# A change to a kernel

A Trainium2 kernel in raw Bass. Each change is traced through the code before it is run; then its result is given, and at the end why.

## The kernel

This version passes the check below. Parts that the changes do not touch are left out, as marked.

~~~python
from contextlib import ExitStack
import numpy as np
import concourse.bass as bass
from concourse import mybir
F32 = mybir.dt.float32
F16 = mybir.dt.float16
ACT = mybir.ActivationFunctionType
ALU = mybir.AluOpType
AX_X = mybir.AxisListType.X
WIN = 7
N = WIN * WIN
SHIFT = 3
HEADS = 8
D = 8
C = HEADS * D
HID = 4 * C
PAIRS = 4
W0 = 64
R = W0 + N
RM = R + 8
T = PAIRS * 2 * N
UP = 2 * PAIRS
UT = 2 * T
HT = UT // 2
HK = HEADS * N
SPAN = 2 * WIN - 1
KEYS = N - 1
BIAS = 2 * KEYS
HALF = KEYS // 2
VC = 2 * D + 2
EPS = 1e-5
U = 8
NVEC = 23 + SPAN
NWT = 896
RING = 4
LAG = 4
FIRST = 7
def swin_block(nc, x, c_vec, c_weights, c_projb, c_keys, c_diag, c_shift, out):
    NSB = x.shape[0]
    ctx = ExitStack()
    with ctx:
        def sb(name, shape, dt=F32):
            return ctx.enter_context(nc.sbuf_tensor(name, shape, dt))
        def ps(name, shape):
            return ctx.enter_context(nc.psum_tensor(name, shape, F32))
        def sem(name):
            return ctx.enter_context(nc.semaphore(name))
# ... lines 48 to 52 left out
        n1w, n1b, n2w, n2b, fc2b, lopart, cpbb1 = (vec[:, n:n + 1] for n in range(7))
# ... lines 54 to 71 left out
        bias_t = sb("bias_t", [BIAS, HEADS, N])
        bias_hi = sb("bias_hi", [BIAS, HEADS, N], F16)
        bias_rows = sb("bias_rows", [BIAS, HEADS, N], F16)
        xin = [sb(f"xin{r}", [R, UP, C]) for r in range(RING)]
        xres = [sb(f"xres{r}", [R, UP, C]) for r in range(RING)]
        sum1 = sb("sum1", [R, UP])
        y0 = sb("y0", [R, UP, C])
        sq1 = sb("sq1", [R, UP, C])
        ss1 = sb("ss1", [R, UP])
        veps1 = sb("veps1", [R, UP])
# ... lines 82 to 84 left out
        hl = sb("hl", [128, 2, 2, 2, T // 2], F16)
        qp = [[sb(f"qp{n}{b}", [128, HEADS, T], F16) for b in range(2)] for n in range(2)]
        kp = [[sb(f"kp{n}{b}", [128, HEADS, T], F16) for b in range(2)] for n in range(2)]
# ... lines 88 to 100 left out
        z1 = sb("z1", [R, UP, C])
# ... lines 102 to 105 left out
        spread = nc.dram_tensor("spread", [HEADS, KEYS, N], F32, kind="Internal").ap()
        S = ps("S", [128, 512])
        ST = ps("ST", [128, 2, 512])
        O = ps("O", [128, 512])
        M = ps("M", [128, 4, 512])
# ... lines 111 to 124 left out
        c_rows_in = sem("c_rows_in")
        c_bias = sem("c_bias")
        c_q = [[sem(f"c_q{n}{b}") for b in range(2)] for n in range(2)]
        s_x = [sem(f"s_x{r}") for r in range(RING)]
        s_sum1 = sem("s_sum1")
        s_y0 = sem("s_y0")
        s_sq1 = sem("s_sq1")
        s_ss1 = sem("s_ss1")
        s_ve1 = sem("s_ve1")
        s_rs1 = sem("s_rs1")
        s_y1 = sem("s_y1")
# ... lines 136 to 140 left out
        s_lo = sem("s_lo")
        s_q = [[sem(f"s_q{n}{b}") for b in range(2)] for n in range(2)]
# ... lines 143 to 163 left out
        s_zTp = sem("s_zTp")
        s_zT = sem("s_zT")
        s_f = sem("s_f")
        s_g = sem("s_g")
# ... lines 168 to 172 left out
        ZEROED = RING + 2
        BLANK = 4
        VALUES = 3 * RING
        C_EXP, C_BASE, C_HID = 2, 10, 19
        def on_chip(u):
            return not isinstance(u, int) or 0 <= u < NSB
        def later(u, k=1):
            return not isinstance(u, int) or u >= k
        def rounds(eng, body):
            for i in range(-3, FIRST):
                body(i, i % 4)
            last = FIRST + 4 * ((NSB - 3 - FIRST) // 4)
            with eng.Fori(FIRST, last - 3, 4) as i:
                for t in range(4):
                    body(i + t, (FIRST + t) % 4)
            for i in range(last, NSB + 4):
                body(i, i % 4)
        def at_unit(i, k, back):
            return i + (k - back) // U, (k - back) % U
        def loaded(u, r):
            return 8 * u + 32 - 8 * (r % RING)
        block = ctx.enter_context(nc.Block())
        @block.sync
        def _(sp):
            sp.dma_start(vec[:], c_vec).then_inc(c_vec_in, 16)
            def held(value):
                return value if isinstance(value, int) else sp.snap(value)
            def load(u, r):
                src, used = [x[u, w] for w in range(2)], held(u - RING + 1)
                if later(u, RING):
                    sp.wait_ge(s_xres, used)
                else:
                    sp.wait_ge(c_zero, u + 1)
                for w in range(2):
                    sp.dma_start(xin[r % RING][W0 * w:W0 * w + N], src[w]).then_inc(s_x[r % RING], 16)
            def store(u, r):
                dst, made = [out[u, w] for w in range(2)], held(u + 1)
                sp.wait_ge(s_res, made)
                for w in range(2):
                    sp.dma_start(dst[w], res[r % 2][W0 * w:W0 * w + N].rearrange("n (a c) -> n a c", c=C)
                                 ).then_inc(s_out[r % 2], 16)
            def load_weights():
                sp.dma_start(weights[:], c_weights).then_inc(c_weights_in, 16)
            def load_constants():
                for dst, src in ((diag, c_diag), (shiftw, c_shift), (projb, c_projb)):
                    sp.dma_start(dst[:], src).then_inc(c_const_in, 16)
            def load_keys(n):
                for b in range(2):
                    sp.dma_start(kp[n][b][0:BIAS], c_keys).then_inc(c_keys_in[n][b], 16)
            def spread_bias():
                sp.wait_ge(c_heads, 3)
                for half in range(2):
                    sp.dma_start(spread[:, HALF * half:HALF * half + HALF], heads[W0 * half:W0 * half + HEADS]
                                 ).then_inc(c_spread, 16)
                sp.wait_ge(c_spread, 32)
                for half in range(2):
                    sp.dma_start(bias_t[KEYS * half:KEYS * half + KEYS], spread.rearrange("h k q -> k h q")
                                 ).then_inc(c_rows_in, 16)
            def spread_parts(u, r, b):
                if b == 0:
                    made, read = held(u + 1), held(U * u - U)
                    sp.wait_ge(s_lo, made)
                    if later(u, 2):
                        sp.wait_ge(s_sh, read)
                q, k = qp[r % 2][b], kp[r % 2][b]
                for qk, dst, order in ((0, q, (0, 1, 0, 1)), (1, k, (0, 1, 1, 0))):
                    for n, s in enumerate(order):
                        part = hl[C * qk:C * qk + C, s, b].rearrange("m a t -> m (a t)")
                        sp.dma_start(dst[BIAS + D * n:BIAS + D * n + D], part).then_inc(s_q[r % 2][b], 16)
            def body(i, m):
                a, n, g = i + 1, i + 3, i - 4
                if on_chip(n):
                    load(n, m + 3)
                if isinstance(i, int) and i == -3:
                    load_weights()
                if isinstance(i, int) and i == -2:
                    load_constants()
                    load_keys(0)
                    spread_bias()
                if on_chip(g):
                    store(g, m)
                if on_chip(a):
                    spread_parts(a, m + 1, 0)
                    spread_parts(a, m + 1, 1)
                if isinstance(i, int) and i == -1:
                    load_keys(1)
            rounds(sp, body)
            for r in range(2):
                sp.wait_ge(s_out[r], 16 * NSB)
        @block.gpsimd
        def _(pool):
# ... lines 264 to 267 left out
            def power_of_distance():
                pool.wait_ge(c_chain, C_BASE)
                nc.gpsimd.tensor_tensor(tab[:, 3, :], tab[:, 2, :], tab[:, 7, :], ALU.pow).then_inc(c_pool, 1)
            def blank_values(r):
                nc.gpsimd.memset(vx[r][:], 0.0).then_inc(c_values, 1)
                pool.wait_ge(c_values, 3 * r + 1)
                nc.gpsimd.memset(vx[r][0:N, :, :, 2 * D:2 * D + 1], 1.0).then_inc(c_values, 1)
                nc.gpsimd.memset(vx[r][W0:W0 + N, :, :, 2 * D + 1:2 * D + 2], 1.0).then_inc(c_values, 1)
                pool.wait_ge(c_values, 3 * r + 3)
            pool.wait_ge(c_zero, ZEROED)
            blank_values(0)
            blank_values(1)
            power_of_distance()
            def shift_rows(u, j):
                g = U * u + j
                pool.wait_ge(s_nm, g + 1)
                if later(u) or j >= LAG:
                    pool.wait_ge(s_sh, g + 1 - LAG)
                nc.gpsimd.tensor_tensor(nmd[j % LAG][:], diag[:], nm[j % LAG][:].unsqueeze(2).broadcast_to([RM, 2 * 4, N]),
                                        ALU.mult).then_inc(s_nmd, 1)
            def ln1_rstd(u):
                pool.wait_ge(s_ve1, u + 1)
                if later(u):
                    pool.wait_ge(s_y1, u)
                nc.gpsimd.tensor_tensor(rstd1[:], veps1[:], mhalf[:], ALU.pow).then_inc(s_rs1, 1)
            def ln1_rows(u):
                pool.wait_ge(s_rs1, u + 1)
                if later(u):
                    pool.wait_ge(s_yTp, u)
                nc.gpsimd.tensor_tensor(y1[:], y0[:], rstd1[:].unsqueeze(2).broadcast_to([R, UP, C]),
                                        ALU.mult).then_inc(s_y1, 1)
            def keep_residual(u, r):
                pool.wait_ge(s_x[r % RING], loaded(u, r))
                if later(u, RING):
                    pool.wait_ge(s_res, u - RING + 1)
                nc.gpsimd.tensor_tensor(xres[r % RING][:], xin[r % RING][:], projb[:].unsqueeze(1).broadcast_to([R, UP, C]),
                                        ALU.add).then_inc(s_xres, 1)
            def ln2_rstd(u):
                pool.wait_ge(s_ve2, u + 1)
                if later(u):
                    pool.wait_ge(s_z1, u)
                nc.gpsimd.tensor_tensor(rstd2[:], veps2[:], mhalf[:], ALU.pow).then_inc(s_rs2, 1)
            def ln2_rows(u):
                pool.wait_ge(s_rs2, u + 1)
                if later(u):
                    pool.wait_ge(s_zTp, u)
                nc.gpsimd.tensor_tensor(z1[:], z0[:], rstd2[:].unsqueeze(2).broadcast_to([R, UP, C]),
                                        ALU.mult).then_inc(s_z1, 1)
            def body(i, m):
                f, n, d = i + 2, i + 3, i - 2
                if isinstance(i, int) and i == 0:
                    blank_values(2)
                    blank_values(3)
                    pool.wait_ge(c_const_in, 48)
                for k in range(U):
                    if k == 0 and on_chip(i):
                        keep_residual(i, m)
                    if on_chip(i):
                        shift_rows(i, k)
                    if k == 1 and on_chip(f):
                        ln1_rows(f)
                    if k == 4 and on_chip(d):
                        ln2_rstd(d)
                        ln2_rows(d)
                    if k == 7 and on_chip(n):
                        ln1_rstd(n)
            rounds(pool, body)
        @block.scalar
        def _(act):
            act.wait_ge(c_vec_in, 16)
            act.wait_ge(c_chain, C_EXP)
            nc.scalar.activation(st[:, 1, :], st[:, 0, :], ACT.Exp, scale=-1.0).then_inc(c_act, 1)
            act.wait_ge(c_act, 1)
            nc.scalar.activation(st[:, 2, 0:3], st[:, 1, 0:3], ACT.Ln, bias=1.0).then_inc(c_act, 1)
            def place_bias(n, b):
                act.wait_ge(c_bias, 1)
                nc.scalar.activation(qp[n][b][0:BIAS].rearrange("p h (w q) -> p h w q", q=N),
                                     bias_rows[:].unsqueeze(2).broadcast_to([BIAS, HEADS, 8, N]), ACT.Copy).then_inc(c_q[n][b], 1)
            def square1(u):
                act.wait_ge(s_y0, u + 1)
                if later(u):
                    act.wait_ge(s_ss1, u)
                nc.scalar.activation(sq1[:], y0[:], ACT.Square).then_inc(s_sq1, 1)
            def high_parts(u, r):
                act.wait_ge(s_qk, u + 1)
                if later(u):
                    for b in range(2):
                        act.wait_ge(s_q[(r + 1) % 2][b], 64 * u + 64 - 64 * ((r + 1) % 2))
                nc.scalar.activation(hl[:, 0].rearrange("m b a t -> m a b t"),
                                     M[:, 0:2, 0:HT].rearrange("m a (b t) -> m a b t", b=2), ACT.Copy).then_inc(s_hi, 1)
            def place_v(u, r):
                act.wait_ge(s_vp, u + 1)
                if not later(u, RING):
                    act.wait_ge(c_values, 3 * u + 3)
                dst = vx[r % RING][:].rearrange("n s h f -> n (s h) f")
                for e in range(2):
                    rows = slice(W0 * e, W0 * e + N)
                    nc.scalar.activation(dst[rows, :, D * e:D * e + D],
                                         M[rows, 2, :].rearrange("n (s d) -> n s d", d=D),
                                         ACT.Copy).then_inc(s_vx, 1)
# ... lines 368 to 374 left out
            def evac_oT(u):
                act.wait_ge(s_oTp, u + 1)
                if later(u):
                    act.wait_ge(s_pj, u)
                nc.scalar.activation(oT[:], M[:, 3, :].rearrange("c (p r) -> c p r", p=4)[:, :, 0:R], ACT.Copy).then_inc(s_oT, 1)
            def square2(u):
                act.wait_ge(s_z0, u + 1)
                if later(u):
                    act.wait_ge(s_ss2, u)
                nc.scalar.activation(sq2[:], z0[:], ACT.Square).then_inc(s_sq2, 1)
            def gelu(u, c):
                act.wait_ge(s_f, 2 * u + 1 + c)
                if c == 0 and later(u):
                    act.wait_ge(s_m, u)
                nc.scalar.activation(gl[:, c], M[:, 2 * c:2 * c + 2, 0:HT], ACT.Gelu,
                                     bias=b1[:, c:c + 1]).then_inc(s_g, 1)
            def evac_m(u):
                act.wait_ge(s_m, u + 1)
                if later(u):
                    act.wait_ge(s_mo, u)
                nc.scalar.activation(mT[:, :, 0:N], M[:, 2, 0:HT].rearrange("c (w n) -> c w n", n=N),
                                     ACT.Identity, bias=fc2b[:, 0:1]).then_inc(s_mT, 1)
            def body(i, m):
                a, n, c, d, e = i + 1, i + 3, i - 1, i - 2, i - 3
                if isinstance(i, int) and i == 0:
                    place_bias(0, 1)
                    act.wait_ge(c_zero, ZEROED)
                for k in range(U):
                    if isinstance(i, int) and i == 0 and k in (5, 7):
                        place_bias(1, k // 7)
                    if k == 0 and on_chip(a):
                        high_parts(a, m + 1)
                    if k == 1 and on_chip(a):
                        place_v(a, m + 1)
                    u, j = at_unit(i, k, 2)
                    if on_chip(u):
                        exp(u, j)
                    if k == 0 and on_chip(d):
                        square2(d)
                    if k == 2 and on_chip(e):
                        gelu(e, 0)
                        gelu(e, 1)
                    if k == 3 and on_chip(n):
                        square1(n)
                    if k == 4 and on_chip(c):
                        evac_oT(c)
                    if k == 5 and on_chip(e):
                        evac_m(e)
            rounds(act, body)
        @block.vector
        def _(dve):
            steps = [0]
            def then(ins):
                steps[0] += 1
                ins.then_inc(c_chain, 1)
                dve.wait_ge(c_chain, steps[0])
            V = nc.vector
            V.memset(S[:], -1.0).then_inc(c_blank, 1)
            V.memset(ST[:], 0.0).then_inc(c_blank, 1)
            V.memset(O[:], 1.0).then_inc(c_blank, 1)
            V.memset(M[:], 0.0).then_inc(c_blank, 1)
            dve.wait_ge(c_vec_in, 16)
            then(V.scalar_tensor_tensor(st[:, 0, 0:3], scal[:, 0:3], -1.0, scal[:, 0:3], ALU.mult, ALU.max))
            then(V.tensor_scalar(st[:, 0, 3:4], scal[:, 3:4], 1.0, None, ALU.mult))
            then(V.tensor_scalar(st[:, 3, 0:3], scal[:, 0:3], 0.0, None, ALU.max))
            dve.wait_ge(c_act, 1)
            then(V.tensor_scalar(st[:, 4, 0:1], st[:, 1, 3:4], 1.0, None, ALU.add))
            then(V.reciprocal(st[:, 5, 0:1], st[:, 4, 0:1]))
            then(V.tensor_scalar(tab[:, 7, :], line, 0.0, st[:, 5, 0:1], ALU.mult, ALU.add))
            dve.wait_ge(c_act, 2)
            then(V.tensor_tensor(st[:, 6, 0:3], st[:, 3, 0:3], st[:, 2, 0:3], ALU.add))
            then(V.tensor_scalar(tab[:, 0, :], line, st[:, 6, 0:1], None, ALU.mult))
            then(V.scalar_tensor_tensor(tab[:, 1, :], tab[:, 0, :], -1.0, tab[:, 0, :], ALU.mult, ALU.max))
            then(V.tensor_scalar(tab[:, 2, :], tab[:, 1, :], st[:, 6, 1:2], 1e-6, ALU.mult, ALU.add))
            then(V.reciprocal(st[:, 7, 0:1], st[:, 6, 2:3]))
            then(V.tensor_scalar(tab[:, 4, :], tab[:, 0, :], 0.0, None, ALU.is_lt))
            then(V.tensor_scalar(tab[:, 5, :], tab[:, 0, :], 0.0, None, ALU.is_gt))
            then(V.tensor_tensor(tab[:, 6, :], tab[:, 5, :], tab[:, 4, :], ALU.subtract))
            dve.wait_ge(c_pool, 1)
            then(V.scalar_tensor_tensor(tab[:, 1, :], tab[:, 3, :], st[:, 7, 0:1], tab[:, 6, :], ALU.mult, ALU.mult))
            then(V.tensor_scalar(sides[:, 0, :], tab[:, 1, :], cpbw1[:, 0:1], None, ALU.mult))
            then(V.tensor_scalar(sides[:, 1, :], tab[:, 1, :], cpbw1[:, 1:2], cpbb1, ALU.mult, ALU.add))
            then(V.tensor_tensor(hidden[:], sides[:, 0, :].unsqueeze(2).broadcast_to([128, SPAN, SPAN]),
                                 sides[:, 1, :].unsqueeze(1).broadcast_to([128, SPAN, SPAN]), ALU.add))
            then(V.tensor_scalar(hidden[:], hidden[:], 0.0, None, ALU.max))
            dve.wait_ge(c_weights_in, 16)
            V.tensor_scalar(wqk[:, 0:C], wqk[:, 0:C], float(D) ** -0.5, None, ALU.mult).then_inc(c_scaled, 1)
            def gather_heads():
                dve.wait_ge(c_tb, 1)
                then(V.tensor_copy(first[:], S[0:W0 + HEADS, 0:N]))
                for src, lo, hi in ((S[0:W0 + HEADS, N:10 * N], 0, 9), (ST[0:W0 + HEADS, 0, 0:10 * N], 9, 19),
                                    (ST[0:W0 + HEADS, 1, 0:5 * N], 19, 24)):
                    part = V.tensor_tensor(heads[:, lo:hi, :], src.rearrange("h (k q) -> h k q", q=N),
                                           first[:].unsqueeze(1).broadcast_to([W0 + HEADS, hi - lo, N]), ALU.subtract)
                    part.then_inc(c_heads, 1)
            def place_bias(n, b):
                dve.wait_ge(c_rows_in, 32)
                then(V.tensor_copy(bias_hi[:], bias_t[:]))
                V.scalar_tensor_tensor(bias_rows[:], bias_hi[:], lopart[0:BIAS], bias_t[:], ALU.mult, ALU.add).then_inc(c_bias, 1)
                dve.wait_ge(c_bias, 1)
                V.tensor_copy(qp[n][b][0:BIAS].rearrange("p h (w q) -> p h w q", q=N),
                              bias_rows[:].unsqueeze(2).broadcast_to([BIAS, HEADS, 8, N])).then_inc(c_q[n][b], 1)
            def ln1_sum(u, r):
                dve.wait_ge(s_x[r % RING], loaded(u, r))
                V.tensor_reduce(sum1[:], xin[r % RING][:], AX_X, ALU.add).then_inc(s_sum1, 1)
            def ln1_center(u, r):
                dve.wait_ge(s_sum1, u + 1)
                if later(u):
                    dve.wait_ge(s_y1, u)
                    dve.wait_ge(s_sq1, u)
                V.scalar_tensor_tensor(y0[:], sum1[:].unsqueeze(2).broadcast_to([R, UP, C]), -1.0 / C, xin[r % RING][:],
                                       ALU.mult, ALU.add).then_inc(s_y0, 1)
            def ln1_var(u):
                dve.wait_ge(s_sq1, u + 1)
                V.tensor_reduce(ss1[:], sq1[:], AX_X, ALU.add).then_inc(s_ss1, 1)
                dve.wait_ge(s_ss1, u + 1)
                if later(u):
                    dve.wait_ge(s_rs1, u)
                V.tensor_scalar(veps1[:], ss1[:], 1.0 / C, EPS, ALU.mult, ALU.add).then_inc(s_ve1, 1)
            def evac_yT(u):
                dve.wait_ge(s_yTp, u + 1)
                if later(u):
                    dve.wait_ge(s_vp, u)
                V.tensor_scalar(yT[:].rearrange("c (p w n) -> c p w n", p=4, w=2),
                                M[:, 1, :].rearrange("c (p w n) -> c p w n", w=2, n=W0)[:, :, :, 0:N], n1w[:, 0:1], n1b[:, 0:1], ALU.mult, ALU.add).then_inc(s_yT, 1)
            def low_parts(u):
                dve.wait_ge(s_hi, u + 1)
                V.tensor_tensor(hl[:, 1].rearrange("m b a t -> m a b t"),
                                M[:, 0:2, 0:HT].rearrange("m a (b t) -> m a b t", b=2),
                                hl[:, 0].rearrange("m b a t -> m a b t"), ALU.subtract).then_inc(s_lo, 1)
            def neg_max(u, j):
                g = U * u + j
                dve.wait_ge(s_sc, g + 1)
                if later(u) or j >= LAG:
                    dve.wait_ge(s_nmd, g + 1 - LAG)
                V.tensor_reduce(nm[j % LAG][:], S[0:RM, 0:HK].rearrange("q (h n) -> q h n", n=N),
                                AX_X, ALU.max, negate=True).then_inc(s_nm, 1)
            def normalise(u, b):
                dve.wait_ge(s_pv, U * u + 4 * b + 4)
                o = O[0:R, 0:PAIRS * 4 * VC].rearrange("r (a f) -> r a f", f=VC)
                V.reciprocal(rec[:], o[:, :, 2 * D:VC]).then_inc(s_rec, 1)
                dve.wait_ge(s_rec, 2 * u + b + 1)
                if b == 0 and later(u):
                    dve.wait_ge(s_oTp, u)
                V.tensor_tensor(on[:, PAIRS * b:PAIRS * b + PAIRS, :].rearrange("r p (h e d) -> r (p h) e d", e=2, d=D),
                                o[:, :, 0:2 * D].rearrange("r a (e d) -> r a e d", d=D),
                                rec[:].unsqueeze(3).broadcast_to([R, 4 * PAIRS, 2, D]), ALU.mult).then_inc(s_on, 1)
            def add_attention(u, r):
                dve.wait_ge(s_pj, u + 1)
                dve.wait_ge(s_xres, u + 1)
                held = xres[r % RING][:].rearrange("r (p h) c -> r p h c", h=2)
                V.tensor_tensor(held, M[0:R, 0, :].rearrange("r (p h c) -> r p h c", h=2, c=C), held,
                                ALU.add).then_inc(s_att, 1)
            def ln2_sum(u, r):
                dve.wait_ge(s_att, u + 1)
                V.tensor_reduce(sum2[:], xres[r % RING][:], AX_X, ALU.add).then_inc(s_sum2, 1)
            def ln2_center(u, r):
                dve.wait_ge(s_sum2, u + 1)
                if later(u):
                    dve.wait_ge(s_z1, u)
                    dve.wait_ge(s_sq2, u)
                V.scalar_tensor_tensor(z0[:], sum2[:].unsqueeze(2).broadcast_to([R, UP, C]), -1.0 / C, xres[r % RING][:],
                                       ALU.mult, ALU.add).then_inc(s_z0, 1)
            def ln2_var(u):
                dve.wait_ge(s_sq2, u + 1)
                V.tensor_reduce(ss2[:], sq2[:], AX_X, ALU.add).then_inc(s_ss2, 1)
                dve.wait_ge(s_ss2, u + 1)
                if later(u):
                    dve.wait_ge(s_rs2, u)
                V.tensor_scalar(veps2[:], ss2[:], 1.0 / C, EPS, ALU.mult, ALU.add).then_inc(s_ve2, 1)
            def evac_zT(u):
                dve.wait_ge(s_zTp, u + 1)
                if later(u):
                    dve.wait_ge(s_f, 2 * u)
                V.tensor_scalar(zT[:].rearrange("c (p w n) -> c p w n", p=4, w=2),
                                M[:, 2, :].rearrange("c (p w n) -> c p w n", w=2, n=W0)[:, :, :, 0:N], n2w[:, 0:1], n2b[:, 0:1], ALU.mult, ALU.add).then_inc(s_zT, 1)
            def result(u, r):
                dve.wait_ge(s_mo, u + 1)
                if later(u, 2):
                    dve.wait_ge(s_out[r % 2], 16 * u - 16 * (r % 2))
                V.tensor_tensor(res[r % 2][:], M[0:R, 3, :], xres[r % RING][:].rearrange("r p c -> r (p c)"),
                                ALU.add).then_inc(s_res, 1)
            def body(i, m):
                a, f, n, c, d, e, g = i + 1, i + 2, i + 3, i - 1, i - 2, i - 3, i - 4
                if isinstance(i, int) and i == -2:
                    gather_heads()
                if isinstance(i, int) and i == 0:
                    place_bias(0, 0)
                for k in range(U):
                    if k == 0:
                        if on_chip(d):
                            ln2_sum(d, m + 2)
                        if on_chip(e):
                            evac_zT(e)
                        if on_chip(c):
                            normalise(c, 0)
                    if k == 4 and on_chip(c):
                        normalise(c, 1)
                    if on_chip(i):
                        neg_max(i, k)
                    if k == 0:
                        if on_chip(g):
                            result(g, m)
                        if on_chip(d):
                            ln2_center(d, m + 2)
                    if k == 1:
                        if on_chip(a):
                            low_parts(a)
                        if on_chip(d):
                            ln2_var(d)
                    if k == 2 and on_chip(n):
                        ln1_sum(n, m + 3)
                    if k == 3 and on_chip(n):
                        ln1_center(n, m + 3)
                    if k == 4 and on_chip(f):
                        evac_yT(f)
                    if k == 5 and on_chip(n):
                        ln1_var(n)
                    if k == 6 and on_chip(c):
                        add_attention(c, m + 3)
            rounds(dve, body)
        @block.tensor
        def _(pe):
            MM = nc.tensor.matmul
            pe.wait_ge(c_vec_in, 16)
            pe.wait_ge(c_blank, BLANK)
            def keep_running(n):
                zeros = mT[:].rearrange("c w n -> c (w n)")
                for _ in range(n):
                    MM(M[W0:W0 + N, 3, 0:HT], zeros[:, 0:N], zeros[:, 0:HT],
                       start=True, stop=True, tile_position=(0, W0))
# ... lines 606 to 608 left out
            for n in range(HALF + 1):
                for half in range(2):
                    kr, kc = divmod(HALF * half + n if n else 0, WIN)
                    dst = S[:] if n < 10 else ST[:, n // 10 - 1, :]
                    mm = MM(dst[W0 * half:W0 * half + HEADS, N * (n % 10):N * (n % 10) + N], cpbw2,
                            hidden[:, kr:kr + WIN, kc:kc + WIN], start=True, stop=True, tile_position=(0, W0 * half))
            mm.then_inc(c_tb, 1)
            def span(j):
                return T // 2 * (j % 2) + 2 * N * ((j % 4) // 2)
            def variant(r, j):
                return 2 * (r % 4 == 3 and j >= 4) + (j % 4 == 3)
            def scores(u, r, j):
                b = j // 4
                if later(u) or j >= 1:
                    pe.wait_ge(s_nm, U * u + j)
                if j % 4 == 0:
                    pe.wait_ge(s_q[r % 2][b], 128 * (u // 2) + 128)
                    if not later(u, 2):
                        pe.wait_ge(c_q[u % 2][b], 1)
                        pe.wait_ge(c_keys_in[u % 2][b], 16)
                q, key, v = qp[r % 2][b], kp[r % 2][b], variant(r, j)
                for w in range(2):
                    t = slice(span(j) + N * w, span(j) + N * w + N)
                    for hp in range(4):
                        for e in range(2):
                            mm = MM(S[W0 * e:W0 * e + N, N * (4 * w + hp):N * (4 * w + hp + 1)], q[:, 2 * hp + e, t],
                                    key[:, 2 * hp + e, t], start=(w == 0 and hp == 0), stop=(v == 0), skip_group_check=True)
                first = 0 if v >= 2 else 4
                for e in range(2 if v else 0):
                    mm = MM(S[W0 * e:W0 * e + N, N * first:HK], shiftw[:, v, 2, :],
                            diag[:, first:8, :].rearrange("r h n -> r (h n)"), start=False, stop=True, skip_group_check=True)
                mm.then_inc(s_sc, 1)
# ... lines 641 to 650 left out
            def shift(u, r, j):
                pe.wait_ge(s_nmd, U * u + j + 1)
                for e in range(2):
                    mm = MM(ST[W0 * e:W0 * e + N, j % 2, 0:HK], shiftw[:, variant(r, j), e, :],
                            nmd[j % LAG][:].rearrange("r h n -> r (h n)"), start=False, stop=True, skip_group_check=True)
                mm.then_inc(s_sh, 1)
            def times_v(u, r, j):
                p = j % 4
                pe.wait_ge(s_e, U * u + j + 1)
                if j == 0:
                    pe.wait_ge(s_vx, 2 * u + 2)
                if p == 0 and (later(u) or j == 4):
                    pe.wait_ge(s_on, 2 * u + j // 4)
                window = 8 * (j // 4) + 4 * ((j % 4) // 2) + j % 2
                for hp in range(4):
                    for w in range(2):
                        mm = MM(O[W0 * w:W0 * w + N, (4 * p + hp) * VC:(4 * p + hp + 1) * VC],
                                pT[j % LAG][:, w, hp, :], vx[r % RING][:, window + 2 * w, hp, :],
                                start=True, stop=True, tile_position=(0, W0 * w))
                mm.then_inc(s_pv, 1)
            def turn_tokens(bank, src, sem_out):
                tokens = src[:].rearrange("r p c -> r (p c)")
                for q in range(4):
                    mm = nc.tensor.transpose(M[:, bank, 2 * W0 * q:2 * W0 * q + R], tokens[:, 2 * C * q:2 * C * q + 2 * C],
                                             ident[0:R, 0:R])
                mm.then_inc(sem_out, 1)
# ... lines 677 to 691 left out
            def room_for_v(u, e, g):
                if on_chip(e):
                    pe.wait_ge(s_zT, e + 1)
                elif later(u):
                    pe.wait_ge(s_vx, 2 * u)
# ... lines 697 to 700 left out
                    for e in range(2):
                        mm = MM(M[W0 * e:W0 * e + N, 2, C * s:C * s + C], yT[:, N * s:N * s + N], wv[:, e, :],
                                start=True, stop=True, tile_position=(0, W0 * e))
                mm.then_inc(s_vp, 1)
            def turn_o(u, e, a):
                pe.wait_ge(s_on, 2 * u + 2)
                if not on_chip(e):
                    pe.wait_ge(s_vx, 2 * a + 2)
                turn_tokens(3, on, s_oTp)
            def project_out(u, f):
                pe.wait_ge(s_oT, u + 1)
                if on_chip(f):
                    pe.wait_ge(s_yT, f + 1)
                for q in range(4):
                    for w in range(2):
                        mm = MM(M[W0 * w:W0 * w + N, 0, 2 * C * q:2 * C * q + 2 * C], oT[:, q, W0 * w:W0 * w + N], wproj,
                                start=True, stop=True, tile_position=(0, W0 * w))
                mm.then_inc(s_pj, 1)
            def turn_z(u, e, a):
                pe.wait_ge(s_z1, u + 1)
                if on_chip(e):
                    pe.wait_ge(s_mT, e + 1)
                else:
                    pe.wait_ge(s_vx, 2 * a + 2)
                turn_tokens(2, z1, s_zTp)
            def fc1(u, c):
                for h in range(2):
                    rows = slice(C * h, C * h + C)
                    mm = MM(M[:, 2 * c + h, 0:HT], w1[rows, 128 * c:128 * c + 128], zT[rows, :], start=True, stop=True)
                mm.then_inc(s_f, 1)
            def fc1_low(u, a, d):
                pe.wait_ge(s_zT, u + 1)
                if on_chip(a):
                    pe.wait_ge(s_lo, a + 1)
                elif on_chip(d):
                    pe.wait_ge(s_att, d + 1)
                fc1(u, 0)
            def fc1_high(u, a, g):
                if on_chip(a):
                    pe.wait_ge(s_vx, 2 * a + 2)
                elif on_chip(g):
                    pe.wait_ge(s_res, g + 1)
                fc1(u, 1)
            def fc2(u):
                pe.wait_ge(s_g, 2 * u + 2)
                for c in range(2):
                    for h in range(2):
                        mm = MM(M[C * h:C * h + C, 2, 0:HT], w2[:, c, :], gl[:, c, h, :],
                                start=(c == 0), stop=(c == 1), tile_position=(0, C * h), skip_group_check=True)
                mm.then_inc(s_m, 1)
            def turn_back(u):
                pe.wait_ge(s_mT, u + 1)
                src = mT[:].rearrange("c w n -> c (w n)")
# ... lines 754 to 757 left out
            def body(i, m):
                a, f, c, d, e, g = i + 1, i + 2, i - 1, i - 2, i - 3, i - 4
                if i == -2:
                    pe.wait_ge(c_weights_in, 16)
                    pe.wait_ge(c_scaled, 1)
                if i == 0:
                    pe.wait_ge(c_const_in, 48)
                for k in range(U):
                    u2, j2 = at_unit(i, k, 2)
                    r2 = m if k >= 2 else m + 3
                    u4, j4 = at_unit(i, k, 4)
                    r4 = m if k >= 4 else m + 3
                    if k == 0 and on_chip(g):
                        turn_back(g)
                    if i == -2 and k in (0, 5) or i == 0 and k in (2, 3, 5, 6, 7):
                        keep_running(1)
                    if i == -1 and k == 5:
                        keep_running(5)
                    if on_chip(i):
                        scores(i, m, k)
                    if k == 1 and on_chip(a):
                        room_for_v(a, e, g)
                    if on_chip(u2):
                        scores_T(u2, r2, j2)
                    if k == 0 and on_chip(a):
                        project_qk(a, d)
                    if k == 1 and on_chip(a):
                        project_v(a)
                    if k == 2 and on_chip(e):
                        fc1_low(e, a, d)
                    if k == 3 and on_chip(e):
                        fc1_high(e, a, g)
                    if k == 4 and on_chip(f):
                        turn_y(f, e)
                    if k == 5 and on_chip(c):
                        turn_o(c, e, a)
                    if k == 6 and on_chip(c):
                        project_out(c, f)
                    if k == 7 and on_chip(d):
                        turn_z(d, e, a)
                    if on_chip(u2):
                        shift(u2, r2, j2)
                    if on_chip(u4):
                        times_v(u4, r4, j4)
                    if k == 4 and on_chip(e):
                        fc2(e)
            for i in range(-3, NSB + 4):
                body(i, i % 4)
def shape_constants():
    ident = np.eye(128, dtype=np.float32)
    co = np.stack(np.meshgrid(np.arange(WIN), np.arange(WIN), indexing="ij")).reshape(2, -1)
    keys = np.zeros((BIAS, HEADS, 8, N), np.float16)
    lopart = np.zeros((128, 1), np.float32)
# ... lines 811 to 813 left out
    part = np.where(np.arange(WIN) < WIN - SHIFT, 0, 1)
# ... lines 815 to 832 left out
def kernel(x, L0_conv_norm1_w, L0_conv_norm1_b, L0_conv_qkv_w, L0_conv_proj_w, L0_conv_proj_b, L0_conv_cpb_w1,
# ... lines 834 to 837 left out
    B, H, W, _ = x.shape
    nh, nw = H // WIN, W // WIN
    def rows(a):
        return np.broadcast_to(np.asarray(a).reshape(1, -1), (R, np.asarray(a).size))
# ... lines 842 to 844 left out
    ident, keys, lopart, diag, shiftw, line = shape_constants()
    def twice(a):
        a = np.asarray(a)
        return np.tile(a.reshape(C, a.size // C), (2, 1))
    def apart(a):
        a = np.asarray(a).reshape(C, -1, a.shape[-1])
        both = np.zeros((2, C, a.shape[1], 2, a.shape[2]), np.float32)
        both[0, :, :, 0], both[1, :, :, 1] = a, a
        return both.reshape(2 * C, -1)
    def every(*a):
        return np.broadcast_to(np.concatenate([np.asarray(v).reshape(-1) for v in a]), (128, sum(np.asarray(v).size for v in a)))
# ... lines 856 to 871 left out
    for name, a in ins.items():
        a = np.ascontiguousarray(a)
        arrays["in_" + name] = a
        aps[name] = nc.dram_tensor("in_" + name, a.shape, mybir.dt.from_np(a.dtype), kind="ExternalInput").ap()
    out = nc.dram_tensor("out", xs.shape, F32, kind="ExternalOutput").ap()
# ... lines 877 to 883 left out
~~~

## The check

Each version is built for the chip and then run in the instruction-level simulator with its race detector on. The run must end, and the outputs must be finite and agree with the reference within bounds. A version can fail by a data race, a semaphore race, a deadlock, NaN or inf, wrong values, a read of memory that it has not written, or a refusal by the build. The simulator fills memory that was never written with NaN and refuses most reads of bytes that still belong to an earlier tile.

## Change 1, to the kernel above

~~~diff
--- before.py
+++ after.py
@@ -178,8 +178,10 @@
             return not isinstance(u, int) or 0 <= u < NSB
         def later(u, k=1):
             return not isinstance(u, int) or u >= k
+        def bank_z(u):
+            return 1 if isinstance(u, int) and u == NSB - 1 else 2
         def rounds(eng, body):
-            for i in range(-3, FIRST):
+            for i in range(-2, FIRST):
                 body(i, i % 4)
             last = FIRST + 4 * ((NSB - 3 - FIRST) // 4)
             with eng.Fori(FIRST, last - 3, 4) as i:
@@ -229,7 +231,7 @@
                     sp.dma_start(bias_t[KEYS * half:KEYS * half + KEYS], spread.rearrange("h k q -> k h q")
                                  ).then_inc(c_rows_in, 16)
             def spread_parts(u, r, b):
-                if b == 0:
+                if b == 0 or not later(u):
                     made, read = held(u + 1), held(U * u - U)
                     sp.wait_ge(s_lo, made)
                     if later(u, 2):
@@ -240,19 +242,23 @@
                         part = hl[C * qk:C * qk + C, s, b].rearrange("m a t -> m (a t)")
                         sp.dma_start(dst[BIAS + D * n:BIAS + D * n + D], part).then_inc(s_q[r % 2][b], 16)
             def body(i, m):
-                a, n, g = i + 1, i + 3, i - 4
-                if on_chip(n):
-                    load(n, m + 3)
-                if isinstance(i, int) and i == -3:
+                a, n, g = i + 1, i + 4, i - 4
+                if isinstance(i, int) and i == -2:
+                    load(0, 0)
                     load_weights()
-                if isinstance(i, int) and i == -2:
+                    load(1, 1)
                     load_constants()
                     load_keys(0)
+                    load(2, 2)
+                    load(3, 3)
                     spread_bias()
+                if on_chip(n) and later(n, RING):
+                    load(n, m)
                 if on_chip(g):
                     store(g, m)
                 if on_chip(a):
-                    spread_parts(a, m + 1, 0)
+                    if later(a):
+                        spread_parts(a, m + 1, 0)
                     spread_parts(a, m + 1, 1)
                 if isinstance(i, int) and i == -1:
                     load_keys(1)
@@ -275,8 +281,8 @@
                 nc.gpsimd.memset(vx[r][W0:W0 + N, :, :, 2 * D + 1:2 * D + 2], 1.0).then_inc(c_values, 1)
                 pool.wait_ge(c_values, 3 * r + 3)
             pool.wait_ge(c_zero, ZEROED)
-            blank_values(0)
-            blank_values(1)
+            for r in range(RING):
+                blank_values(r)
             power_of_distance()
             def shift_rows(u, j):
                 g = U * u + j
@@ -313,23 +319,25 @@
                     pool.wait_ge(s_zTp, u)
                 nc.gpsimd.tensor_tensor(z1[:], z0[:], rstd2[:].unsqueeze(2).broadcast_to([R, UP, C]),
                                         ALU.mult).then_inc(s_z1, 1)
+            ln1_rstd(0)
+            ln1_rows(0)
+            ln1_rstd(1)
             def body(i, m):
                 f, n, d = i + 2, i + 3, i - 2
                 if isinstance(i, int) and i == 0:
-                    blank_values(2)
-                    blank_values(3)
                     pool.wait_ge(c_const_in, 48)
+                    keep_residual(0, 0)
                 for k in range(U):
-                    if k == 0 and on_chip(i):
+                    if k == 0 and on_chip(i) and later(i):
                         keep_residual(i, m)
                     if on_chip(i):
                         shift_rows(i, k)
-                    if k == 1 and on_chip(f):
+                    if k == 1 and on_chip(f) and later(f):
                         ln1_rows(f)
                     if k == 4 and on_chip(d):
                         ln2_rstd(d)
                         ln2_rows(d)
-                    if k == 7 and on_chip(n):
+                    if k == 7 and on_chip(n) and later(n, 2):
                         ln1_rstd(n)
             rounds(pool, body)
         @block.scalar
@@ -394,16 +402,26 @@
                     act.wait_ge(s_mo, u)
                 nc.scalar.activation(mT[:, :, 0:N], M[:, 2, 0:HT].rearrange("c (w n) -> c w n", n=N),
                                      ACT.Identity, bias=fc2b[:, 0:1]).then_inc(s_mT, 1)
+            def spread_first_parts():
+                act.wait_ge(s_lo, 1)
+                for qk, dst, order in ((0, qp[0][0], (0, 1, 0, 1)), (1, kp[0][0], (0, 1, 1, 0))):
+                    for n, s in enumerate(order):
+                        part = hl[C * qk:C * qk + C, s, 0].rearrange("m a t -> m (a t)")
+                        nc.scalar.dma_start(dst[BIAS + D * n:BIAS + D * n + D], part).then_inc(s_q[0][0], 16)
+            square1(0)
+            square1(1)
             def body(i, m):
                 a, n, c, d, e = i + 1, i + 3, i - 1, i - 2, i - 3
+                early = isinstance(i, int) and i in (1, 2)
                 if isinstance(i, int) and i == 0:
                     place_bias(0, 1)
                     act.wait_ge(c_zero, ZEROED)
                 for k in range(U):
-                    if isinstance(i, int) and i == 0 and k in (5, 7):
-                        place_bias(1, k // 7)
-                    if k == 0 and on_chip(a):
+                    if k == (2 if early else 0) and on_chip(a):
                         high_parts(a, m + 1)
+                    if isinstance(i, int) and i == -1 and k == 0:
+                        square1(2)
+                        spread_first_parts()
                     if k == 1 and on_chip(a):
                         place_v(a, m + 1)
                     u, j = at_unit(i, k, 2)
@@ -414,7 +432,7 @@
                     if k == 2 and on_chip(e):
                         gelu(e, 0)
                         gelu(e, 1)
-                    if k == 3 and on_chip(n):
+                    if k == 3 and on_chip(n) and later(n, 3):
                         square1(n)
                     if k == 4 and on_chip(c):
                         evac_oT(c)
@@ -429,6 +447,23 @@
                 ins.then_inc(c_chain, 1)
                 dve.wait_ge(c_chain, steps[0])
             V = nc.vector
+            def ln1_sum(u, r):
+                dve.wait_ge(s_x[r % RING], loaded(u, r))
+                V.tensor_reduce(sum1[:], xin[r % RING][:], AX_X, ALU.add).then_inc(s_sum1, 1)
+            def ln1_center(u, r):
+                dve.wait_ge(s_sum1, u + 1)
+                if later(u):
+                    dve.wait_ge(s_y1, u)
+                    dve.wait_ge(s_sq1, u)
+                V.scalar_tensor_tensor(y0[:], sum1[:].unsqueeze(2).broadcast_to([R, UP, C]), -1.0 / C, xin[r % RING][:],
+                                       ALU.mult, ALU.add).then_inc(s_y0, 1)
+            def ln1_var(u):
+                dve.wait_ge(s_sq1, u + 1)
+                V.tensor_reduce(ss1[:], sq1[:], AX_X, ALU.add).then_inc(s_ss1, 1)
+                dve.wait_ge(s_ss1, u + 1)
+                if later(u):
+                    dve.wait_ge(s_rs1, u)
+                V.tensor_scalar(veps1[:], ss1[:], 1.0 / C, EPS, ALU.mult, ALU.add).then_inc(s_ve1, 1)
             V.memset(S[:], -1.0).then_inc(c_blank, 1)
             V.memset(ST[:], 0.0).then_inc(c_blank, 1)
             V.memset(O[:], 1.0).then_inc(c_blank, 1)
@@ -437,6 +472,8 @@
             then(V.scalar_tensor_tensor(st[:, 0, 0:3], scal[:, 0:3], -1.0, scal[:, 0:3], ALU.mult, ALU.max))
             then(V.tensor_scalar(st[:, 0, 3:4], scal[:, 3:4], 1.0, None, ALU.mult))
             then(V.tensor_scalar(st[:, 3, 0:3], scal[:, 0:3], 0.0, None, ALU.max))
+            ln1_sum(0, 0)
+            ln1_center(0, 0)
             dve.wait_ge(c_act, 1)
             then(V.tensor_scalar(st[:, 4, 0:1], st[:, 1, 3:4], 1.0, None, ALU.add))
             then(V.reciprocal(st[:, 5, 0:1], st[:, 4, 0:1]))
@@ -446,6 +483,7 @@
             then(V.tensor_scalar(tab[:, 0, :], line, st[:, 6, 0:1], None, ALU.mult))
             then(V.scalar_tensor_tensor(tab[:, 1, :], tab[:, 0, :], -1.0, tab[:, 0, :], ALU.mult, ALU.max))
             then(V.tensor_scalar(tab[:, 2, :], tab[:, 1, :], st[:, 6, 1:2], 1e-6, ALU.mult, ALU.add))
+            ln1_var(0)
             then(V.reciprocal(st[:, 7, 0:1], st[:, 6, 2:3]))
             then(V.tensor_scalar(tab[:, 4, :], tab[:, 0, :], 0.0, None, ALU.is_lt))
             then(V.tensor_scalar(tab[:, 5, :], tab[:, 0, :], 0.0, None, ALU.is_gt))
@@ -459,6 +497,9 @@
             then(V.tensor_scalar(hidden[:], hidden[:], 0.0, None, ALU.max))
             dve.wait_ge(c_weights_in, 16)
             V.tensor_scalar(wqk[:, 0:C], wqk[:, 0:C], float(D) ** -0.5, None, ALU.mult).then_inc(c_scaled, 1)
+            ln1_sum(1, 1)
+            ln1_center(1, 1)
+            ln1_var(1)
             def gather_heads():
                 dve.wait_ge(c_tb, 1)
                 then(V.tensor_copy(first[:], S[0:W0 + HEADS, 0:N]))
@@ -468,29 +509,13 @@
                                            first[:].unsqueeze(1).broadcast_to([W0 + HEADS, hi - lo, N]), ALU.subtract)
                     part.then_inc(c_heads, 1)
             def place_bias(n, b):
-                dve.wait_ge(c_rows_in, 32)
-                then(V.tensor_copy(bias_hi[:], bias_t[:]))
-                V.scalar_tensor_tensor(bias_rows[:], bias_hi[:], lopart[0:BIAS], bias_t[:], ALU.mult, ALU.add).then_inc(c_bias, 1)
-                dve.wait_ge(c_bias, 1)
+                if n == 0:
+                    dve.wait_ge(c_rows_in, 32)
+                    then(V.tensor_copy(bias_hi[:], bias_t[:]))
+                    V.scalar_tensor_tensor(bias_rows[:], bias_hi[:], lopart[0:BIAS], bias_t[:], ALU.mult, ALU.add).then_inc(c_bias, 1)
+                    dve.wait_ge(c_bias, 1)
                 V.tensor_copy(qp[n][b][0:BIAS].rearrange("p h (w q) -> p h w q", q=N),
                               bias_rows[:].unsqueeze(2).broadcast_to([BIAS, HEADS, 8, N])).then_inc(c_q[n][b], 1)
-            def ln1_sum(u, r):
-                dve.wait_ge(s_x[r % RING], loaded(u, r))
-                V.tensor_reduce(sum1[:], xin[r % RING][:], AX_X, ALU.add).then_inc(s_sum1, 1)
-            def ln1_center(u, r):
-                dve.wait_ge(s_sum1, u + 1)
-                if later(u):
-                    dve.wait_ge(s_y1, u)
-                    dve.wait_ge(s_sq1, u)
-                V.scalar_tensor_tensor(y0[:], sum1[:].unsqueeze(2).broadcast_to([R, UP, C]), -1.0 / C, xin[r % RING][:],
-                                       ALU.mult, ALU.add).then_inc(s_y0, 1)
-            def ln1_var(u):
-                dve.wait_ge(s_sq1, u + 1)
-                V.tensor_reduce(ss1[:], sq1[:], AX_X, ALU.add).then_inc(s_ss1, 1)
-                dve.wait_ge(s_ss1, u + 1)
-                if later(u):
-                    dve.wait_ge(s_rs1, u)
-                V.tensor_scalar(veps1[:], ss1[:], 1.0 / C, EPS, ALU.mult, ALU.add).then_inc(s_ve1, 1)
             def evac_yT(u):
                 dve.wait_ge(s_yTp, u + 1)
                 if later(u):
@@ -547,7 +572,7 @@
                 if later(u):
                     dve.wait_ge(s_f, 2 * u)
                 V.tensor_scalar(zT[:].rearrange("c (p w n) -> c p w n", p=4, w=2),
-                                M[:, 2, :].rearrange("c (p w n) -> c p w n", w=2, n=W0)[:, :, :, 0:N], n2w[:, 0:1], n2b[:, 0:1], ALU.mult, ALU.add).then_inc(s_zT, 1)
+                                M[:, bank_z(u), :].rearrange("c (p w n) -> c p w n", w=2, n=W0)[:, :, :, 0:N], n2w[:, 0:1], n2b[:, 0:1], ALU.mult, ALU.add).then_inc(s_zT, 1)
             def result(u, r):
                 dve.wait_ge(s_mo, u + 1)
                 if later(u, 2):
@@ -560,10 +585,18 @@
                     gather_heads()
                 if isinstance(i, int) and i == 0:
                     place_bias(0, 0)
+                early = isinstance(i, int) and i in (1, 2)
+                final = isinstance(i, int) and i == NSB + 1
+                if isinstance(i, int) and i == -1:
+                    ln1_sum(n, m + 3)
+                    ln1_center(n, m + 3)
                 for k in range(U):
                     if k == 0:
                         if on_chip(d):
                             ln2_sum(d, m + 2)
+                        if final:
+                            ln2_center(d, m + 2)
+                            ln2_var(d)
                         if on_chip(e):
                             evac_zT(e)
                         if on_chip(c):
@@ -572,23 +605,24 @@
                         normalise(c, 1)
                     if on_chip(i):
                         neg_max(i, k)
+                    if isinstance(i, int) and i == 0 and k in (6, 7):
+                        place_bias(1, k - 6)
                     if k == 0:
                         if on_chip(g):
                             result(g, m)
-                        if on_chip(d):
+                        if on_chip(d) and not final:
                             ln2_center(d, m + 2)
-                    if k == 1:
-                        if on_chip(a):
-                            low_parts(a)
-                        if on_chip(d):
-                            ln2_var(d)
-                    if k == 2 and on_chip(n):
+                    if k == (3 if early else 1) and on_chip(a):
+                        low_parts(a)
+                    if k == 1 and on_chip(d) and not final:
+                        ln2_var(d)
+                    if k == 2 and on_chip(n) and later(n, 3):
                         ln1_sum(n, m + 3)
-                    if k == 3 and on_chip(n):
+                    if k == 3 and on_chip(n) and later(n, 3):
                         ln1_center(n, m + 3)
                     if k == 4 and on_chip(f):
                         evac_yT(f)
-                    if k == 5 and on_chip(n):
+                    if k == 5 and on_chip(n) and later(n, 2):
                         ln1_var(n)
                     if k == 6 and on_chip(c):
                         add_attention(c, m + 3)
@@ -704,7 +738,9 @@
                 mm.then_inc(s_vp, 1)
             def turn_o(u, e, a):
                 pe.wait_ge(s_on, 2 * u + 2)
-                if not on_chip(e):
+                if u == NSB - 1:
+                    pe.wait_ge(s_g, 2 * e + 2)
+                elif not on_chip(e):
                     pe.wait_ge(s_vx, 2 * a + 2)
                 turn_tokens(3, on, s_oTp)
             def project_out(u, f):
@@ -718,11 +754,13 @@
                 mm.then_inc(s_pj, 1)
             def turn_z(u, e, a):
                 pe.wait_ge(s_z1, u + 1)
-                if on_chip(e):
+                if u == NSB - 1:
+                    pe.wait_ge(s_g, 2 * e + 1)
+                elif on_chip(e):
                     pe.wait_ge(s_mT, e + 1)
                 else:
                     pe.wait_ge(s_vx, 2 * a + 2)
-                turn_tokens(2, z1, s_zTp)
+                turn_tokens(bank_z(u), z1, s_zTp)
             def fc1(u, c):
                 for h in range(2):
                     rows = slice(C * h, C * h + C)
@@ -742,8 +780,8 @@
                     pe.wait_ge(s_res, g + 1)
                 fc1(u, 1)
             def fc2(u):
-                pe.wait_ge(s_g, 2 * u + 2)
                 for c in range(2):
+                    pe.wait_ge(s_g, 2 * u + 1 + c)
                     for h in range(2):
                         mm = MM(M[C * h:C * h + C, 2, 0:HT], w2[:, c, :], gl[:, c, h, :],
                                 start=(c == 0), stop=(c == 1), tile_position=(0, C * h), skip_group_check=True)
@@ -772,7 +810,7 @@
                     if i == -2 and k in (0, 5) or i == 0 and k in (2, 3, 5, 6, 7):
                         keep_running(1)
                     if i == -1 and k == 5:
-                        keep_running(5)
+                        keep_running(10)
                     if on_chip(i):
                         scores(i, m, k)
                     if k == 1 and on_chip(a):
@@ -799,9 +837,9 @@
                         shift(u2, r2, j2)
                     if on_chip(u4):
                         times_v(u4, r4, j4)
-                    if k == 4 and on_chip(e):
+                    if k == {NSB: 6, NSB + 1: 7}.get(i, 4) and on_chip(e):
                         fc2(e)
-            for i in range(-3, NSB + 4):
+            for i in range(-2, NSB + 4):
                 body(i, i % 4)
 def shape_constants():
     ident = np.eye(128, dtype=np.float32)
~~~

### Trace

1. The diff, in order.
- `bank_z(u)`: PSUM bank 1 of M for unit NSB-1, else 2. `rounds` and the PE loop start at -2.
- SP: loads 0..3 hoisted (xin, s_x). Load of unit i+4 at trip i. `spread_parts` for unit 0 keeps only b=1, with its own s_lo wait.
- Pool: all vx blanks first. rstd(0), rows(0), rstd(1) and keep_residual(0) hoisted.
- ACT: `spread_first_parts` DMAs into qp[0][0] and kp[0][0] (s_q[0][0]). Early squares. high_parts at k=2 for i=1,2.
- DVE: LN1 of units 0, 1, 2 hoisted. place_bias(1, b) moves here. low_parts at k=3 for i=1,2. Final-trip LN2 order changed. evac_zT reads bank_z.
- PE: turn_o and turn_z waits for the last unit. fc2 waits per c (s_g, M bank 2). keep_running(10). fc2 moved to k=6 and k=7 at i=NSB, NSB+1.

2. Load counts. `loaded(0,0)` = 32, `loaded(1,1)` = 8+32-8 = 32, `loaded(4,0)` = 64. Each load adds 2×16. Does load(4) at SP trip 0 overwrite xin[0] too soon? It waits s_xres ≥ 1, set by keep_residual(0). Pool issues that after ln1_rows(0), whose s_rs1/s_ve1 chain lies after ln1_center(0). For i=7, load(11) waits s_xres ≥ 8, set by keep_residual(7), which waits result(3) in DVE trip 7. That needs only SP work already issued. No cycle.

3. Does the Fori load a unit past the end? The largest loop trip is last-1. The variant rule `r % 4 == 3 and j >= 4` fits four units an image, so NSB is taken as a multiple of 4. Then (NSB-10)%4 = 2, last = NSB-5, and the largest n is NSB-2. In range on that reading; the shape lines are left out.

4. Start-up order. The `then` count is unchanged by the LN1 calls: tab[:,2] is still step 10 = C_BASE, and st[:,0] is complete at 2 = C_EXP. DVE center(0) raises s_y0 to 1. ACT square1(0) follows Ln, which needs nothing further from DVE. ln1_var(0) gets s_sq1 = 1, Pool rstd(0) gets s_ve1 = 1, and rows(0) gives s_y1 = 1. DVE center(1) waits s_y1 ≥ 1 and s_sq1 ≥ 1. In DVE trip -1, center(2) waits s_y1 ≥ 2. That is Pool rows(1), which waits s_yTp ≥ 1 from turn_y(0), a PE trip -2 instruction. The chain has no loop in the printed lines.

5. Split spreading. ACT issues 8 DMAs on s_q[0][0], reaching 128, after s_lo ≥ 1. ACT waits s_lo after high_parts(0) and square1(2), and DVE low_parts(0) follows center(2), so both advance. high_parts(1) waits 64·1+64-0 = 128 on s_q[0][b]. Can SP increments for unit 2 meet that same wait? They follow s_lo ≥ 3 and s_sh ≥ 8, both later than high_parts(1) and scores(0). The counter has one meaning at each wait. Destination rows 96..127 come from partition starts BIAS + 8n, each within one tensor.

6. Early high/low at i=1,2. ACT runs high_parts(a) at k=2 and DVE runs low_parts(a) at k=3 after neg_max(i,3). PE scores(i,4) needs only that neg_max. fc1_low is off chip for i<3. turn_y writes bank 1 at k=4; its waits are left out. No deadlock is visible. place_v ahead of high_parts touches bank 2 only.

7. Last unit's transpose. turn_z(NSB-1) at i=NSB+1, k=7 writes bank 1 and waits s_g ≥ 2(NSB-2)+1. The last reader of banks 0,1 is gelu(NSB-2, 0), which that value covers. evac_zT(NSB-1) reads the same bank_z, and fc1_low(NSB-1) waits s_zT ≥ NSB before refilling bank 1. turn_o(NSB-1) writes bank 3 after s_g ≥ 2(NSB-3)+2, so gelu(NSB-3, 1) has finished. Both hold.

8. Final LN2. ln2_center and ln2_var for unit NSB-1 run before evac_zT(NSB-2). ln2_var waits s_sq2, from ACT square2(d) at k=0, which needs s_z0 just produced. It closes.

9. fc2. The new wait is `pe.wait_ge(s_g, 2 * u + 1 + c)`, and the matmuls write `M[C * h:C * h + C, 2, 0:HT]`: bank 2, all 128 partitions, 392 columns. Before, 2u+2 was required ahead of any of them. gelu(u,c) reads `M[:, 2 * c:2 * c + 2, 0:HT]`, so gelu(u,1) reads banks 2 and 3. fc1(u,1) wrote banks 2·1+h = 2 and 3, so bank 2 holds the second GELU input. With c=0 the matmul now needs only s_g = 2u+1, the end of gelu(u,0). Is gelu(u,1) ordered before it some other way?

10. Test in a middle trip, i=20, e=17, k=4. times_v(20,0) waits s_e ≥ 161, exp(20,0), which ACT issues before both gelus at k=2. scores(20,4) waits s_nm ≥ 164, a DVE event independent of gelu. turn_y(22,17) might wait for s_g; its body is left out. So the middle trip stays undecided.

11. Test where turn_y is absent. At i=NSB+2, unit u=NSB-1, only e and g are on chip. PE runs fc1_low, fc1_high, then at k=4 fc2. Between fc1_high and fc2 nothing is issued: scores, scores_T, turn_o, turn_z, shift and times_v are all off chip (u4 = NSB+2 at k=4). ACT runs gelu(u,0), increments s_g to 2NSB-1, then runs gelu(u,1). PE is released by 2NSB-1 and writes bank 2 with start=True while gelu(u,1) reads it. The wait for 2NSB comes only before the c=1 matmuls. fc2(NSB-2) at i=NSB+1, k=7 has the same gap, as turn_z waits only 2e+1. At i=NSB, turn_o's 2e+2 closes it.

12. The Trainium skill's PSUM page says TensorE writing and ScalarE reading one bank × quadrant at once is a collision and must be guarded by semaphore. Here the same bytes are also overwritten, a write-after-read with no order.

13. Weighing. Loads, LN1 hoists, ACT DMAs and the bank-1 transpose are ordered by quoted waits. The unguarded fc2 c=0 write against gelu(u,1)'s read is unordered for at least units NSB-2 and NSB-1, and on the last one the two naturally overlap. Wrong values could follow, but the race is reported first. The forecast is a data race on M bank 2.

Verdict before the run: it fails with a data race (chance of passing: 4 in 100).

### Result

The version failed with a data race.

~~~text
PsumBankConflict: PSUM bank conflict (core 0): PE WRITE(M) and the earlier Activation READ(M) both use PSUM bank 6, partitions 0-31, and nothing orders them: the earlier instruction is Activation instruction #63 and engine PE is only synchronized with Activation instructions through #62.
Prior Instruction I-1482 : ACT Activation wait:S[s_f]>=2 out=[dt.float32@gl_set+784:[[1568, 128], [1, 784]]] in=[dt.float32@M_set+1024:[[2048, 128], [512, 2], [1, 392]], dt.float32@vec_set+8:[[36, 128], [1, 1]], 1, 0] func=ActivationFunctionType.Gelu  update:S[s_g]++1
Current Instruction I-5168 :  PE Matmult wait:S[s_g]>=1 out=[dt.float32@M_set+1024:[[2048, 64], [1, 392]]] in=[dt.float32@gl_set:[[1568, 128], [1, 392]], dt.float32@weights_set+768:[[896, 128], [1, 64]]] start_tensor_calc=True stop_tensor_calc=False tile_size=(128, 64) tile_position=(0, 0) 
~~~

## Trying a fix

Steps 9 to 13 found this fault; the message shows it at unit 0. PE's `s_g>=1` matmul, fc2(0) with c=0, writes PSUM bank 6, M's bank 2, unordered with Activation #63, gelu(0,1). The repair must count both GELUs before the first write.

~~~diff
--- before.py
+++ after.py
@@ -781,6 +781,6 @@
                 fc1(u, 1)
             def fc2(u):
+                pe.wait_ge(s_g, 2 * u + 2)
                 for c in range(2):
-                    pe.wait_ge(s_g, 2 * u + 1 + c)
                     for h in range(2):
                         mm = MM(M[C * h:C * h + C, 2, 0:HT], w2[:, c, :], gl[:, c, h, :],
~~~

With s_g at 2u+2, gelu(u,1) has finished reading banks 2 and 3 before fc2 overwrites bank 2, in every trip. Both GELUs are issued without needing fc2 of the same unit, so no new cycle arises, and the later fc2 positions stay. The wait `2 * e + 1` in turn_z covers only bank 1 and is sound. A second fault in the reordered start or in left-out lines could still show, but the printed waits look consistent. Chance of passing: 88 in 100.

The patched version passed the check.

The run confirms the cause and the patch: the check passed, and it was not run on a chip. The patch cures the fault and gives up the overlap of the c=0 matmuls with `gelu(u, 1)`; the rest of the change stays. The forecast's "covers only bank 1" is false: with c=0, `M[:, 2 * c:2 * c + 2, 0:HT]` is banks 0 and 1, so `2 * e + 1` covers both.

## Why change 1 failed

By the Trainium skill's PSUM page, a TensorE write and a ScalarE read of one bank and quadrant must be ordered. Before the change, one wait for 2u+2 ahead of the loop guarded both the operand `gl` and the bank overwritten.

A chip would be at risk too. The page gives error 1004 and wrong reads for such a collision, and the c=0 matmul also overwrites the second GELU's input.

The trace in hindsight. The forecast before the first run was right. Step 9 decided it, and step 11 proved the gap at the tail.

Step 6 is false in "PE scores(i,4) needs only that neg_max". For j=4, j % 4 == 0, so `pe.wait_ge(s_q[r % 2][b], 128 * (u // 2) + 128)` also applies, and for u=1 also c_q and c_keys_in.

Step 1 overstates one item: for unit 2 only `ln1_sum` and `ln1_center` move ahead, while `ln1_var(2)` stays at k=5 of trip -1.

Step 10 left the ordinary trips undecided because turn_y's body is left out. The first run settles this for unit 0 at i=3: nothing there orders the pair. Step 3 rested on a guess that NSB is a multiple of 4. Step 11's proof concerned the last units, whereas the reported pair is the first unit's. The patched version's wait does not depend on the trip, so it covers all of them.

To carry over. When one wait is split into smaller per-chunk waits, check for each chunk every bank that it overwrites as well as the operand it reads, since the old threshold may also have protected a reader of the output bank.
